# Shorter start-up of the chunk pipeline: a separate semaphore for the identity load, later weight waits on the tensor engine, earlier first broadcasts, and the D product of chunk 0 placed later on the scalar engine

A Trainium2 kernel in raw Bass, reviewed for correctness before it was run.

## The reference

~~~python
import numpy as np
import jax
import jax.numpy as jnp
def _softmax(x, axis=-1):
    return jax.nn.softmax(x, axis=axis)
def _gelu(x):
    return jax.nn.gelu(x, approximate=True)
def _silu(x):
    return jax.nn.silu(x)
def _sigmoid(x):
    return jax.nn.sigmoid(x)
def _layernorm(x, axis=-1, eps=1e-05):
    m = jnp.mean(x, axis=axis, keepdims=True)
    v = jnp.var(x, axis=axis, keepdims=True)
    return (x - m) / jnp.sqrt(v + eps)
def _scatter_add(tgt, idx, src, axis=0):
    return tgt.at[idx].add(src)
def _segment_sum(src, seg, n):
    return jax.ops.segment_sum(src, seg, n)
kernel_name = 'mk_cond_resid_d1_seqx_r2_e45556'
def setup_inputs(seed: int=0):
    np.random.seed(seed)
    _w = jnp.asarray
    def _rec_inputs():
        import jax
        import jax.numpy as jnp
        _rk = jax.random.key(seed)
        x = -0.0003929 + 0.9999 * jax.random.normal(jax.random.fold_in(_rk, 1), (4, 1024, 512), jnp.float32)
        _lenS = 1024 - jax.random.randint(jax.random.fold_in(_rk, 7), (4,), 0, max(1, 1024 // 4) + 1, jnp.int32)
        _lenS2 = 1024 - jax.random.randint(jax.random.fold_in(_rk, 8), (4,), 0, max(1, 1024 // 4) + 1, jnp.int32)
        cond_2048 = 0.00782532 + 1.00527 * jax.random.normal(jax.random.fold_in(_rk, 11), (4, 1024), jnp.float32)
        return (x, cond_2048)
    x, cond_2048 = _rec_inputs()
    def _L0_cond_setup():
        import jax, jax.numpy as jnp
        import numpy as np
        B, S, D_MODEL, D_INNER, D_STATE = (4, 2048, 512, 1024, 16)
        key = jax.random.key(seed)
        ks = jax.random.split(key, 12)
        inp = {'x': jax.random.normal(ks[0], (B, S, D_MODEL), jnp.float32), 't_emb': jax.random.normal(ks[1], (B, D_INNER), jnp.float32), 'W_in': jax.random.normal(ks[2], (2 * D_INNER, D_MODEL), jnp.float32) * 0.02, 'W_conv': jax.random.normal(ks[3], (D_INNER, 1, 4), jnp.float32) * 0.1, 'b_conv': jnp.zeros((D_INNER,), jnp.float32), 'ln_g': jnp.ones((D_INNER,), jnp.float32), 'ln_b': jnp.zeros((D_INNER,), jnp.float32), 'W_xproj': jax.random.normal(ks[4], (3 * D_STATE, D_INNER), jnp.float32) * 0.02, 'W_dt': jax.random.normal(ks[5], (D_STATE, D_STATE), jnp.float32) * 0.01, 'b_dt': jax.random.uniform(ks[6], (D_STATE,), jnp.float32) * 0.1, 'A_log': jax.random.normal(ks[7], (D_STATE,), jnp.float32) * 0.1, 'D': jnp.ones((D_INNER,), jnp.float32) * 0.1, 'W_out': jax.random.normal(ks[8], (D_MODEL, D_INNER), jnp.float32) * 0.02}
        return inp
    _L0_cond_all = _L0_cond_setup()
    _L0_cond_in = {k: v for k, v in _L0_cond_all.items() if k in ('W_in', 'W_conv', 'b_conv', 'ln_g', 'ln_b', 'W_xproj', 'W_dt', 'b_dt', 'A_log', 'D', 'W_out')}
    del _L0_cond_all
    return {'x': x, 'cond_2048': cond_2048, 'L0_cond_W_in': _L0_cond_in['W_in'], 'L0_cond_W_conv': _L0_cond_in['W_conv'], 'L0_cond_b_conv': _L0_cond_in['b_conv'], 'L0_cond_ln_g': _L0_cond_in['ln_g'], 'L0_cond_ln_b': _L0_cond_in['ln_b'], 'L0_cond_W_xproj': _L0_cond_in['W_xproj'], 'L0_cond_W_dt': _L0_cond_in['W_dt'], 'L0_cond_b_dt': _L0_cond_in['b_dt'], 'L0_cond_A_log': _L0_cond_in['A_log'], 'L0_cond_D': _L0_cond_in['D'], 'L0_cond_W_out': _L0_cond_in['W_out']}
def reference(x, cond_2048, L0_cond_W_in, L0_cond_W_conv, L0_cond_b_conv, L0_cond_ln_g, L0_cond_ln_b, L0_cond_W_xproj, L0_cond_W_dt, L0_cond_b_dt, L0_cond_A_log, L0_cond_D, L0_cond_W_out):
    import jax
    import jax.numpy as jnp
    def _L0_cond_ref(x, t_emb, W_in, W_conv, b_conv, ln_g, ln_b, W_xproj, W_dt, b_dt, A_log, D, W_out):
        import jax, jax.numpy as jnp
        import numpy as np
        B, S, D_MODEL, D_INNER, D_STATE = (4, 2048, 512, 1024, 16)
        d_inner = W_conv.shape[0]
        d_state = A_log.shape[0]
        xr, gate = jnp.split(x @ W_in.T, 2, axis=-1)
        xr = xr + t_emb[:, None, :]
        xc = jax.lax.conv_general_dilated(xr.transpose(0, 2, 1), W_conv, (1,), [(3, 0)], feature_group_count=d_inner, dimension_numbers=('NCH', 'OIH', 'NCH')) + b_conv[None, :, None]
        xc = jax.nn.silu(xc).transpose(0, 2, 1)
        mu = xc.mean(-1, keepdims=True)
        var = xc.var(-1, keepdims=True)
        xn = (xc - mu) / jnp.sqrt(var + 1e-05) * ln_g + ln_b
        Bm, Cm, dt = jnp.split(xn @ W_xproj.T, 3, axis=-1)
        dt = jnp.tanh(dt @ W_dt.T + b_dt) * 0.01
        A = -jnp.tanh(A_log)
        Ad = 1.0 + dt * A
        Bd = Bm * jnp.minimum(jnp.linalg.norm(xn, axis=-1, keepdims=True), 1.0)
        h0 = jnp.zeros((xn.shape[0], d_state, d_inner), xn.dtype)
        def step(h, inputs):
            ad, bd, xt, ct = inputs
            h = jnp.clip(h * ad[:, :, None] + bd[:, :, None] * xt[:, None, :], -10.0, 10.0)
            yt = jnp.einsum('bd,bdh->bh', ct, h)
            return (h, yt)
        _, ys = jax.lax.scan(step, h0, (Ad.transpose(1, 0, 2), Bd.transpose(1, 0, 2), xn.transpose(1, 0, 2), Cm.transpose(1, 0, 2)))
        y = ys.transpose(1, 0, 2) + D * xn
        return y * jax.nn.silu(gate) @ W_out.T
    x = x + _L0_cond_ref(x, cond_2048, L0_cond_W_in, L0_cond_W_conv, L0_cond_b_conv, L0_cond_ln_g, L0_cond_ln_b, L0_cond_W_xproj, L0_cond_W_dt, L0_cond_b_dt, L0_cond_A_log, L0_cond_D, L0_cond_W_out)
    return x
_drawn_inputs = setup_inputs
def setup_inputs(seed=0):
    import zlib
    import numpy as np
    out = dict(_drawn_inputs(seed))
    spreads = {'L0_cond_b_conv': (0.0, 0.1),
     'L0_cond_ln_g': (1.0, 0.2),
     'L0_cond_ln_b': (0.0, 0.1),
     'L0_cond_D': (0.10000000149011612, 0.6)}
    factors = {'L0_cond_W_dt': 8.0, 'L0_cond_b_dt': 8.0, 'L0_cond_A_log': 8.0}
    for name, (base, spread) in spreads.items():
        noise = np.random.default_rng([zlib.crc32(name.encode()), seed]).standard_normal(out[name].shape)
        drawn = base * np.exp(spread * noise) if base else spread * noise
        out[name] = jnp.asarray(drawn.astype(out[name].dtype))
    for name, factor in factors.items():
        out[name] = (out[name] * factor).astype(out[name].dtype)
    return out
~~~

## The kernel before

This version passed the check below.

~~~python
from contextlib import ExitStack
import concourse.bass as bass
from concourse import mybir
F32 = mybir.dt.float32
BF16 = mybir.dt.bfloat16
ALU = mybir.AluOpType
ACT = mybir.ActivationFunctionType
P = 128
B, S, DM, DI, NS = 4, 1024, 512, 1024, 16
TAPS = 4
T = 32
NCH = S // T
TOK = B * T
NT = DI // P
KC = DM // P
HALF = DI // 2
GRP = 16
NG = T // GRP
SLOTS = T // 4
RING = 16
XB = 4
SPLIT = 3
XROWS = 2 * SPLIT
XK = XROWS * 4 * B
FIRST, SECOND, LATE = 5, 8, 2
PRM_DMAS = 2 * B
EPS = 1e-5
LIM = 10.0
HIST = TAPS - 1
DMA = 16
XW = 3
V_AT = (3, 4, 6)
PR_AT = (24, 26, 27, 28, 29, 31)
STATS, XT, XR0, PROJ, TOK0, TOK1, XR1, GATE0, GATE1 = range(9)
V_BCONV, V_G, V_B, V_D, V_TEMB, V_ALL = TAPS, TAPS + 1, TAPS + 2, TAPS + 3, TAPS + 4, TAPS + 4 + B
def job(k, place):
    if isinstance(k, int):
        if k == -2:
            return (XT, XR0, XR1).index(place)
        if k == NCH - 2:
            return 9 * k + 12 + (STATS, PROJ, TOK0, TOK1, GATE0, GATE1).index(place)
    return k * 9 + (12 + place)
def job_bank(k, par, place):
    return job(k, place) % 2 if isinstance(k, int) else (par + place) % 2
def build(nc, x, vec, w_in, w_out, w_bc, w_dtx, w_dt, nvec, sel, ident, perm, mask, out):
    with ExitStack() as ctx:
        def sb(name, shape, dt=F32):
            return ctx.enter_context(nc.sbuf_tensor(name, shape, dt))
        def ps(name):
            return ctx.enter_context(nc.psum_tensor(name, [P, 512], F32))
        def sem(name):
            return ctx.enter_context(nc.semaphore(name))
        w_in_s = sb("w_in_s", [P, KC, 2 * DI])
        w_out_s = sb("w_out_s", [P, NT, DM])
        w_proj = sb("w_proj", [P, NT, 32, 3])
        w_dtx_s = sb("w_dtx_s", [NS, NT, P])
        w_dt_s = sb("w_dt_s", [NS, 32])
        vec_s = sb("vec_s", [P, NT, V_ALL])
        nvec_s = sb("nvec_s", [P, 2])
        neg_a = sb("neg_a", [P, 2])
        sel_s = sb("sel_s", [XK, 4, P], BF16)
        ident_s = sb("ident_s", [P, P])
        perm_s = sb("perm_s", [P, P])
        mask_s = sb("mask_s", [P, 8])
        mean_w = sb("mean_w", [P, 32])
        pick_w = sb("pick_w", [P, P])
        ones_w = sb("ones_w", [P, 32])
        zeros = sb("zeros", [P, T])
        conv_bias = sb("conv_bias", [P, NT, B])
        neg_w = sb("neg_w", [P, NT, TAPS])
        w_sum = sb("w_sum", [P, NT, 2])
        x_in = sb("x_in", [P, DM])
        x_t = sb("x_t", [P, 2, KC, TOK])
        taps = [sb(f"taps{q}", [P, 4, TAPS, B, HIST + T]) for q in range(2)]
        cv = [sb(f"cv{q}", [P, 512]) for q in range(2)]
        cv2 = sb("cv2", [P, 512])
        xn = sb("xn", [P, NT, TOK])
        sq = sb("sq", [P, NT, TOK])
        st = sb("st", [P, 3, TOK])
        st_part = sb("st_part", [P, 2 * TOK])
        rs = sb("rs", [P, 2, TOK])
        d_xn = [sb(f"d_xn{i}", [P, NT, TOK]) for i in range(2)]
        gate = [sb(f"gate{i}", [P, NT, TOK]) for i in range(2)]
        pr = sb("pr", [P, TOK])
        x_tok = [sb(f"x_tok{h}", [P, 512]) for h in range(2)]
        rem = sb("rem", [P, 512])
        parts = [sb(f"parts{h}", [P, SPLIT, 512], BF16) for h in range(2)]
        xs = [sb(f"xs{i}", [XK, T // 4, 512], BF16) for i in range(2)]
        prm = sb("prm", [P, 4, T])
        tmp = sb("tmp", [P, 4, T])
        prod = sb("prod", [P, 2, T])
        inv = sb("inv", [P, T])
        cp = sb("cp", [P, T])
        par = [sb(f"par{i}", [P, 3, T]) for i in range(2)]
        cw = [sb(f"cw{g}", [P, 4 * (4 * 32 + 8)]) for g in range(NG)]
        w = sb("w", [P, 512])
        g = sb("g", [P, RING, 512])
        y_row = [sb(f"y_row{i}", [P, 512]) for i in range(2)]
        y_sum = [sb(f"y_sum{i}", [P, 32, GRP]) for i in range(2)]
        yg = [sb(f"yg{i}", [P, NT * B, T]) for i in range(2)]
        x_res = sb("x_res", [P, DM])
        o_sb = [sb(f"o_sb{i}", [P, DM]) for i in range(2)]
        xb = [ps(f"xb{i}") for i in range(XB)]
        y_ps = ps("y_ps")
        a_ps = [ps(f"a_ps{i}") for i in range(2)]
        b_ps = ps("b_ps")
        first_loaded, second_loaded, late_loaded = sem("first_loaded"), sem("second_loaded"), sem("late_loaded")
        x_loaded, res_loaded, prm_loaded, xs_loaded, stored = (
            sem(n) for n in ("x_loaded", "res_loaded", "prm_loaded", "xs_loaded", "stored"))
        a_full, a_free, b_full = (sem(n) for n in ("a_full", "a_free", "b_full"))
        xt_ready, silu_done, sq_done = (sem(n) for n in ("xt_ready", "silu_done", "sq_done"))
        taps_free, conv_step, conv_done = ([sem(f"{n}{q}") for q in range(2)] for n in ("taps_free", "conv_step", "conv_done"))
        var_step, ln_step, ln_done, xn_ready, sq_n_done, dxn_ready, gate_ready = (
            sem(n) for n in ("var_step", "ln_step", "ln_done", "xn_ready", "sq_n_done", "dxn_ready", "gate_ready"))
        pr_ready, tok_ready, hi_ready, rem_ready, mid_ready, lo_ready = (
            sem(n) for n in ("pr_ready", "tok_ready", "hi_ready", "rem_ready", "mid_ready", "lo_ready"))
        th_ready, a_ready, prod_ready, inv_ready, par_ready, cp_ready, cw_ready = (
            sem(n) for n in ("th_ready", "a_ready", "prod_ready", "inv_ready", "par_ready", "cp_ready", "cw_ready"))
        x_bc, x_used, clipped, y_batch, y_rows, y_turned, y_summed, gated, out_rows, out_ready = (
            sem(n) for n in ("x_bc", "x_used", "clipped", "y_batch", "y_rows", "y_turned", "y_summed", "gated", "out_rows", "out_ready"))
        consts_set, w_dt_made, w_dt_ready, bias_step, bias_ready, cw_zero, a_made = (
            sem(n) for n in ("consts_set", "w_dt_made", "w_dt_ready", "bias_step", "bias_ready", "cw_zero", "a_made"))
        partial_full, partial_ready = sem("partial_full"), sem("partial_ready")
        bn_ready, u_ready, var_ready, std_ready, rstd_ready = (sem(n) for n in ("bn_ready", "u_ready", "var_ready", "std_ready", "rstd_ready"))
        def chan(jh):
            return (jh % 2) * HALF + (jh // 2) * P
        def chunks(eng, one):
            first = 3
            for k in range(-2, first):
                one(k, k % 2)
            turns = (NCH - 3 - first) // 2
            with eng.Fori(0, turns) as i:
                one(i * 2 + first, first % 2)
                one(i * 2 + (first + 1), (first + 1) % 2)
            for k in range(first + 2 * turns, NCH + 1):
                one(k, k % 2)
        def at(k, which):
            return isinstance(k, int) and k == which
        def has(k, lo, hi):
            return lo <= k <= hi if isinstance(k, int) else True
        def conv(eng, two, c, quad):
            eng.wait_ge(a_free, job(c - 2, (XR0, XR1)[quad]) + 1)
            if has(c, 1, NCH):
                eng.wait_ge(silu_done, c * 2 + (quad - 1))
            tp, total, step, n = taps[quad], cv[quad], conv_step[quad], c * 4
            by_tap = "p (a b t) -> p a b t"
            eng.tensor_tensor(total[:, :].rearrange(by_tap, a=4, b=B), tp[:, :, 0, :, 0:T], tp[:, :, 1, :, 1:1 + T], ALU.add).then_inc(step, 1)
            eng.tensor_tensor(two[:, :].rearrange(by_tap, a=4, b=B), tp[:, :, 2, :, 2:2 + T], tp[:, :, 3, :, 3:3 + T], ALU.add).then_inc(step, 1)
            eng.wait_ge(step, n + 2)
            eng.tensor_tensor(total[:, :], total[:, :], two[:, :], ALU.add).then_inc(step, 1)
            eng.tensor_copy(tp[:, :, :, :, 0:HIST].rearrange("p a k b t -> p (a k b) t"),
                            tp[:, :, :, :, T:T + HIST].rearrange("p a k b t -> p (a k b) t")).then_inc(taps_free[quad], 1)
            eng.wait_ge(step, n + 3)
            rows = total[:, :].rearrange("p (a t) -> p a t", t=T)
            eng.tensor_tensor(rows, rows, conv_bias[:, 4 * quad:4 * quad + 4, :].rearrange("p a b -> p (a b)").unsqueeze(2)
                              .to_broadcast([P, 16, T]), ALU.add).then_inc(step, 1)
            eng.wait_ge(step, n + 4)
            eng.sem_inc(conv_done[quad], 1)
        block = ctx.enter_context(nc.Block())
        @block.sync
        def _(sp):
            w_rows = w_in.rearrange("(c p) n -> p c n", p=P)
            quad_cols = [[slice(HALF * h + 2 * P * quad, HALF * h + 2 * P * (quad + 1)) for h in range(2)] for quad in range(2)]
            sp.dma_start(x_in[:, :], x[:, 0:T, :]).then_inc(x_loaded, DMA)
            for dst, src in ((ident_s[:, :], ident), (vec_s[:, :, :], vec), (nvec_s[:, :], nvec)):
                sp.dma_start(dst, src).then_inc(first_loaded, DMA)
            for cols in quad_cols[0]:
                sp.dma_start(w_in_s[:, :, cols], w_rows[:, :, cols]).then_inc(first_loaded, DMA)
            for cols in quad_cols[1]:
                sp.dma_start(w_in_s[:, :, cols], w_rows[:, :, cols]).then_inc(second_loaded, DMA)
            for dst, src in ((w_proj[:, :, :, :], w_bc), (w_dtx_s[:, :, :], w_dtx), (w_dt_s[:, :], w_dt),
                             (sel_s[:, :, :], sel), (perm_s[:, :], perm), (mask_s[:, :], mask)):
                sp.dma_start(dst, src).then_inc(second_loaded, DMA)
            for dst, src in ((w_in_s[:, :, DI:2 * DI], w_rows[:, :, DI:2 * DI]), (w_out_s[:, :, :], w_out)):
                sp.dma_start(dst, src).then_inc(late_loaded, DMA)
            def one(k, kp):
                np_ = (kp + 1) % 2
                def val(v):
                    return v if isinstance(v, int) else sp.snap(v)
                k0, k1, k2, steps = val(k), val(k + 1), val(k + 2), val(k * T)
                lo_h = [val(k * 2 + (3 + h)) for h in range(2)]
                turned = val(job(k, XT) + 1) if has(k, -2, NCH - 3) else None
                at_prev, at_this, at_next = val((k - 1) * T), val(k * T), val((k + 3) * T)
                if has(k, -2, NCH - 4):
                    sp.wait_ge(a_full, turned)
                    sp.dma_start(x_in[:, :], x[:, bass.ds(at_next, T), :]).then_inc(x_loaded, DMA)
                if has(k, -1, NCH - 2):
                    sp.wait_ge(pr_ready, k2)
                    for b in range(B):
                        sp.dma_start(prm[32 * b:32 * b + 32, 0:3, :], pr[0:96, T * b:T * b + T]).then_inc(prm_loaded, DMA)
                        sp.dma_start(prm[32 * b:32 * b + 32, 3, :], pr[96:P, T * b:T * b + T]).then_inc(prm_loaded, DMA)
                    if has(k, 1, NCH):
                        sp.wait_ge(x_bc, steps)
                    for h in range(2):
                        sp.wait_ge(lo_ready, lo_h[h])
                        wide = xs[np_][:, :, :].ap[0][0]
                        for part in range(SPLIT):
                            rows = bass.AP(tensor=xs[np_][:, :, :].tensor, offset=(2 * part + h) * wide,
                                           ap=[[XROWS * wide, 4 * B], [512, T // 4], [1, 512]])
                            sp.dma_start(rows, parts[h][:, part, :]).then_inc(xs_loaded, DMA)
                if has(k, 1, NCH):
                    sp.wait_ge(out_ready, k0)
                    sp.dma_start(out[:, bass.ds(at_prev, T), :], o_sb[np_][:, :]).then_inc(stored, DMA)
                if has(k, 0, NCH - 1):
                    sp.dma_start(x_res[:, :], x[:, bass.ds(at_this, T), :]).then_inc(res_loaded, DMA)
            chunks(sp, one)
            sp.wait_ge(stored, DMA * NCH)
        @block.tensor
        def _(pe):
            def open_job(k, place):
                n = job(k, place)
                if not isinstance(n, int) or n >= 2:
                    pe.wait_ge(a_free, n - 1)
            def in_quad(k, kp, chunk_par, place, quad, col0, s):
                if s == 0:
                    open_job(k, place)
                jh = 4 * quad + s
                for c in range(KC):
                    mm = pe.matmul(a_ps[job_bank(k, kp, place)][:, TOK * s:TOK * s + TOK],
                                   w_in_s[:, c, col0 + chan(jh):col0 + chan(jh) + P],
                                   x_t[:, chunk_par, c, :], start=(c == 0), stop=(c == KC - 1))
                if s == 3:
                    mm.then_inc(a_full, 1)
            def x_transpose(k, kp):
                open_job(k, XT)
                pe.wait_ge(x_loaded, (k + 3) * DMA)
                for c in range(KC):
                    mm = pe.transpose(a_ps[job_bank(k, kp, XT)][:, TOK * c:TOK * c + TOK],
                                      x_in[:, P * c:P * c + P], ident_s[:, :])
                mm.then_inc(a_full, 1)
            def bring_x(k, kp, t):
                q = t // (T // 4)
                if isinstance(k, int) and k == 0 and t < XB:
                    pass
                else:
                    pe.wait_ge(x_used, k * T + (t - XB + 1))
                pe.matmul(xb[t % XB][:, :], sel_s[:, q, :], xs[kp][:, t % (T // 4), :],
                          start=True, stop=True).then_inc(x_bc, 1)
            def contract(k, slot):
                grp, r = slot // 4, slot % 4
                pe.wait_ge(clipped, k * T + 4 * slot + 4)
                if r == 0:
                    if grp == 0:
                        pe.wait_ge(cw_ready, k * 2 + 1)
                    else:
                        pe.wait_ge(cw_ready, k * 2 + 2)
                    if not (isinstance(k, int) and k == 0 and grp == 0):
                        pe.wait_ge(y_rows, k * 2 + grp)
                for c in range(4):
                    t = 4 * slot + c
                    s = 4 * r + c
                    mm = pe.matmul(y_ps[32 * c:32 * c + 32, :], cw[grp][:, 32 * s:32 * s + 32], g[:, t % RING, :],
                                   start=(r == 0), stop=(r == 3), tile_position=(0, 32 * c))
                mm.then_inc(y_batch, 1)
            def y_turn(k, grp):
                pe.wait_ge(y_rows, k * 2 + (grp + 1))
                if grp == 1:
                    pe.wait_ge(y_turned, k * 2 + 1)
                elif not (isinstance(k, int) and k == 0):
                    pe.wait_ge(out_rows, k)
                for j in range(4):
                    mm = pe.transpose(b_ps[:, P * j:P * j + P], y_row[grp][:, P * j:P * j + P], perm_s[:, :])
                mm.then_inc(b_full, 1)
            def out_part(k, kp, quarter):
                if quarter == 0:
                    pe.wait_ge(gated, k * 2 + 2)
                jh = quarter
                mm = pe.matmul(b_ps[:, :], yg[kp][:, B * jh:B * jh + B, :], w_out_s[:, jh, :],
                               start=(jh == 0), stop=(jh == NT - 1))
                if jh == NT - 1:
                    mm.then_inc(b_full, 1)
            def stats_partial(k, kp):
                open_job(k, STATS)
                if at(k, -1):
                    pe.wait_ge(consts_set, 1)
                pe.wait_ge(sq_done, k * 2 + 4)
                for part, src in ((0, xn), (1, sq)):
                    for jh in range(NT):
                        c = jh % 4
                        mm = pe.matmul(a_ps[job_bank(k, kp, STATS)][32 * c:32 * c + 32, TOK * part:TOK * part + TOK],
                                       mean_w[:, :], src[:, jh, :], start=(jh < 4), stop=(jh >= 4), tile_position=(0, 32 * c))
                mm.then_inc(partial_full, 1)
            def stats_total(k, kp):
                pe.wait_ge(partial_ready, k + 2)
                pe.matmul(a_ps[job_bank(k, kp, STATS)][:, 2 * TOK:4 * TOK], pick_w[:, :], st_part[:, :],
                          start=True, stop=True).then_inc(a_full, 1)
            def project(k, kp, part):
                if part == 0:
                    open_job(k, PROJ)
                    pe.wait_ge(sq_n_done, k * 2 + 4)
                    if at(k, -1):
                        pe.wait_ge(w_dt_ready, 1)
                for jh in range(4 * part, 4 * part + 4):
                    for kind in range(4):
                        lhs = w_cols[:, jh, 32 * kind:32 * kind + 32] if kind < 3 else ones_w[:, :]
                        mm = pe.matmul(a_ps[job_bank(k, kp, PROJ)][32 * kind:32 * kind + 32, 0:TOK], lhs,
                                       (xn if kind < 3 else sq)[:, jh, :], start=(jh == 0), stop=(jh == NT - 1),
                                       tile_position=(0, 32 * kind))
                if part == 1:
                    mm.then_inc(a_full, 1)
            w_cols = w_proj[:, :, :, :].rearrange("p a s k -> p a (s k)")
            def to_tokens(k, kp, h):
                place = (TOK0, TOK1)[h]
                open_job(k, place)
                for j in range(4):
                    mm = pe.transpose(a_ps[job_bank(k, kp, place)][:, P * j:P * j + P], xn[:, 2 * j + h, :], ident_s[:, :])
                mm.then_inc(a_full, 1)
            pe.wait_ge(first_loaded, FIRST * DMA)
            def one(k, kp):
                np_ = (kp + 1) % 2
                scan, front1, front2 = has(k, 0, NCH - 1), has(k, -2, NCH - 3), has(k, -1, NCH - 2)
                back = has(k, 1, NCH)
                for slot in range(SLOTS):
                    for s in range(4):
                        t = 4 * slot + s
                        if scan:
                            if t + XB - 1 < T:
                                bring_x(k, kp, t + XB - 1)
                        if t + XB - 1 >= T and has(k, -1, NCH - 2):
                            if t + XB - 1 == T:
                                pe.wait_ge(xs_loaded, (k + 2) * (2 * SPLIT * DMA))
                            bring_x(k + 1, np_, t + XB - 1 - T)
                        if s == 1:
                            if slot == 0 and back:
                                contract(k - 1, SLOTS - 1)
                            if slot > 0 and scan:
                                contract(k, slot - 1)
                        if slot == 0 and s == 0 and front2:
                            stats_partial(k, kp)
                        if slot == 0 and s == 2 and front2:
                            stats_total(k, kp)
                        if slot == 0 and s == 3 and front1:
                            x_transpose(k, kp)
                        if slot == 1 and s == 0 and back:
                            y_turn(k - 1, 1)
                        if slot == 1 and front1:
                            if s == 0:
                                pe.wait_ge(xt_ready, k + 3)
                            in_quad(k, kp, kp, XR0, 0, 0, s)
                        if slot in (2, 5) and back:
                            out_part(k - 1, np_, 4 * (slot == 5) + s)
                        if slot == 3 and s < 2 and front2:
                            project(k, kp, s)
                        if slot == 3 and s >= 2 and front2:
                            to_tokens(k, kp, s - 2)
                        if slot == 4 and s == 0 and at(k, -2):
                            pe.wait_ge(second_loaded, SECOND * DMA)
                        if slot == 5 and s == 0 and at(k, -2):
                            for jh in range(NT):
                                mm = pe.matmul(b_ps[:, 32 * jh:32 * jh + 32], w_dtx_s[:, jh, :], w_dt_s[:, :], start=True, stop=True)
                            mm.then_inc(w_dt_made, 1)
                        if slot == 6 and s == 0 and at(k, -1):
                            pe.wait_ge(late_loaded, LATE * DMA)
                        if slot == 4 and front1:
                            in_quad(k, kp, kp, XR1, 1, 0, s)
                        if slot == 6 and front2:
                            in_quad(k, kp, np_, GATE0, 0, DI, s)
                        if slot == 6 and s == 3 and scan:
                            y_turn(k, 0)
                        if slot == 7 and front2:
                            in_quad(k, kp, np_, GATE1, 1, DI, s)
            chunks(pe, one)
        @block.scalar
        def _(act):
            def take(k, kp, place):
                act.wait_ge(a_full, job(k, place) + 1)
                return a_ps[job_bank(k, kp, place)]
            def start():
                act.wait_ge(first_loaded, FIRST * DMA)
                act.activation(neg_a[:, 0:1], nvec_s[:, 0:1], ACT.Tanh).then_inc(a_made, 1)
                act.wait_ge(a_made, 1)
                act.activation(neg_a[:, 1:2], neg_a[:, 0:1], ACT.Copy, scale=-0.01).then_inc(a_made, 1)
                act.wait_ge(a_made, 2)
            def gates(k, kp, place, quad, chunk_par):
                src = take(k, kp, place)
                if has(k, 1, NCH):
                    act.wait_ge(gated, k * 2)
                act.activation(gate[chunk_par][:, 4 * quad:4 * quad + 4, :].rearrange("p a b -> p (a b)"), src[:, :],
                               ACT.Silu).then_inc(a_free, 1)
            def rows_out(k, grp):
                act.wait_ge(y_batch, k * SLOTS + 4 * (grp + 1))
                if has(k, 1, NCH):
                    act.wait_ge(b_full, k * 3 - (2 if grp == 0 else 1))
                act.activation(y_row[grp][:, :], y_ps[:, :], ACT.Copy).then_inc(y_rows, 1)
            def turned_out(k, grp):
                act.wait_ge(b_full, k * 3 + (grp + 1))
                if has(k, 1, NCH):
                    act.wait_ge(gated, k * 2 + (grp - 1))
                act.activation(y_sum[grp][:, :, :].rearrange("p a t -> p (a t)"), b_ps[:, :], ACT.Copy).then_inc(y_turned, 1)
            def product_out(k, kp):
                act.wait_ge(b_full, k * 3 + 3)
                if has(k, 1, NCH):
                    act.wait_ge(stored, k * DMA)
                act.activation(o_sb[kp][:, :], b_ps[:, :], ACT.Copy).then_inc(out_rows, 1)
            def silu(c, quad):
                act.wait_ge(conv_done[quad], c + 1)
                part = xn[:, 4 * quad:4 * quad + 4, :].rearrange("p a b -> p (a b)")
                act.activation(part, cv[quad][:, :], ACT.Silu).then_inc(silu_done, 1)
                act.wait_ge(silu_done, c * 2 + (quad + 1))
                act.activation(sq[:, 4 * quad:4 * quad + 4, :].rearrange("p a b -> p (a b)"), part,
                               ACT.Square).then_inc(sq_done, 1)
            def tap_products(k, kp, quad):
                src = take(k, kp, (XR0, XR1)[quad])
                act.wait_ge(taps_free[quad], k + 3)
                for d in range(4):
                    for tap in range(TAPS):
                        last = act.activation(taps[quad][:, d, tap, :, HIST:HIST + T],
                                              src[:, TOK * d:TOK * d + TOK].rearrange("p (b t) -> p b t", b=B),
                                              ACT.Copy, scale=vec_s[:, 4 * quad + d, tap:tap + 1])
                last.then_inc(a_free, 1)
            def one(k, kp):
                np_ = (kp + 1) % 2
                scan, front1, front2 = has(k, 0, NCH - 1), has(k, -2, NCH - 3), has(k, -1, NCH - 2)
                back = has(k, 1, NCH)
                if at(k, -1):
                    start()
                if front2:
                    act.wait_ge(partial_full, k + 2)
                    bank = a_ps[job_bank(k, kp, STATS)]
                    act.activation(st_part[:, :], bank[:, 0:2 * TOK], ACT.Copy).then_inc(partial_ready, 1)
                if back:
                    rows_out(k - 1, 1)
                if front2:
                    src = take(k, kp, STATS)
                    act.activation(st[:, 0, :], src[:, 2 * TOK:3 * TOK], ACT.Copy)
                    act.activation(st[:, 1, :], src[:, 2 * TOK:3 * TOK], ACT.Square)
                    act.activation(st[:, 2, :], src[:, 3 * TOK:4 * TOK], ACT.Copy, bias=EPS).then_inc(a_free, 1)
                if front1:
                    src = take(k, kp, XT)
                    act.activation(x_t[:, kp, :, :].rearrange("p a b -> p (a b)"), src[:, :], ACT.Copy).then_inc(xt_ready, 1)
                    act.wait_ge(xt_ready, k + 3)
                    act.sem_inc(a_free, 1)
                if front2:
                    act.wait_ge(var_ready, k + 2)
                    act.activation(rs[:, 1, :], rs[:, 0, :], ACT.Sqrt).then_inc(std_ready, 1)
                if back:
                    turned_out(k - 1, 1)
                if front2:
                    for quad in range(2):
                        act.wait_ge(ln_done, k * 2 + (3 + quad))
                        for jh in range(4 * quad, 4 * quad + 4):
                            last = act.activation(xn[:, jh, :], xn[:, jh, :], ACT.Identity, bias=vec_s[:, jh, V_B:V_B + 1],
                                                  scale=vec_s[:, jh, V_G:V_G + 1])
                        last.then_inc(xn_ready, 1)
                        act.wait_ge(xn_ready, k * 2 + (3 + quad))
                        act.activation(sq[:, 4 * quad:4 * quad + 4, :].rearrange("p a b -> p (a b)"),
                                       xn[:, 4 * quad:4 * quad + 4, :].rearrange("p a b -> p (a b)"),
                                       ACT.Square).then_inc(sq_n_done, 1)
                if front1:
                    tap_products(k, kp, 0)
                if front2:
                    src = take(k, kp, PROJ)
                    if has(k, 0, NCH):
                        act.wait_ge(prm_loaded, (k + 1) * (PRM_DMAS * DMA))
                    act.activation(pr[:, :], src[:, 0:TOK], ACT.Copy).then_inc(pr_ready, 1)
                    act.wait_ge(pr_ready, k + 2)
                    act.sem_inc(a_free, 1)
                    for h in range(2):
                        src = take(k, kp, (TOK0, TOK1)[h])
                        if has(k, 0, NCH):
                            act.wait_ge(lo_ready, k * 2 + (h + 1))
                            act.wait_ge(xs_loaded, (k + 1) * (2 * SPLIT * DMA))
                        act.activation(x_tok[h][:, :], src[:, :], ACT.Copy).then_inc(tok_ready, 1)
                        act.activation(parts[h][:, 0, :], src[:, :], ACT.Copy).then_inc(hi_ready, 1)
                        act.wait_ge(hi_ready, k * 2 + (3 + h))
                        act.wait_ge(tok_ready, k * 2 + (3 + h))
                        act.sem_inc(a_free, 1)
                    if has(k, 1, NCH):
                        act.wait_ge(y_summed, k * 2)
                    for jh in range(NT):
                        last = act.activation(d_xn[np_][:, jh, :], xn[:, jh, :], ACT.Copy, scale=vec_s[:, jh, V_D:V_D + 1])
                    last.then_inc(dxn_ready, 1)
                if scan:
                    rows_out(k, 0)
                if front2:
                    for h in range(2):
                        act.wait_ge(rem_ready, k * 2 + (3 + h))
                        act.activation(parts[h][:, 1, :], x_tok[h][:, :], ACT.Copy).then_inc(mid_ready, 1)
                    act.wait_ge(prm_loaded, (k + 2) * (PRM_DMAS * DMA))
                    act.activation(tmp[:, 2, :], prm[:, 2, :], ACT.Tanh, bias=nvec_s[:, 1:2]).then_inc(th_ready, 1)
                    act.wait_ge(th_ready, k + 2)
                    act.activation(tmp[:, 3, :], tmp[:, 2, :], ACT.Copy, scale=neg_a[:, 1:2], bias=1.0).then_inc(a_ready, 1)
                    act.activation(tmp[:, 1, :], prm[:, 3, :], ACT.Sqrt).then_inc(bn_ready, 1)
                if front1:
                    tap_products(k, kp, 1)
                if back:
                    product_out(k - 1, np_)
                if front1:
                    silu(k + 2, 0)
                if scan:
                    turned_out(k, 0)
                if front1:
                    silu(k + 2, 1)
                if front2:
                    gates(k, kp, GATE0, 0, np_)
                    gates(k, kp, GATE1, 1, np_)
            chunks(act, one)
        @block.vector
        def _(dve):
            dve.memset(pick_w[:, :], 0.0).then_inc(bias_step, 1)
            dve.wait_ge(bias_step, 1)
            for c in range(4):
                dve.memset(pick_w[32 * c:32 * c + 1, :], 1.0)
            dve.memset(mean_w[:, :], 1.0 / DI)
            dve.memset(zeros[:, :], 0.0)
            dve.memset(g[:, RING - 1, :], 0.0)
            dve.memset(ones_w[:, :], 1.0).then_inc(consts_set, 1)
            dve.wait_ge(first_loaded, FIRST * DMA)
            w_v = vec_s[:, :, 0:TAPS]
            dve.tensor_scalar(neg_w[:, :, :], w_v, -1.0, None, ALU.mult).then_inc(bias_step, 1)
            dve.tensor_tensor(w_sum[:, :, :], w_v[:, :, 0:2], w_v[:, :, 2:4], ALU.add).then_inc(bias_step, 1)
            dve.wait_ge(bias_step, 3)
            for quad in range(2):
                for d in range(4):
                    jh = 4 * quad + d
                    for b in range(B):
                        last = dve.tensor_scalar(taps[quad][:, d, :, b, 0:HIST],
                                                 neg_w[:, jh, :].unsqueeze(2).to_broadcast([P, TAPS, HIST]),
                                                 vec_s[:, jh, V_TEMB + b:V_TEMB + b + 1], None, ALU.mult)
                last.then_inc(taps_free[quad], 1)
            dve.tensor_tensor(w_sum[:, :, 0:1], w_sum[:, :, 0:1], w_sum[:, :, 1:2], ALU.add).then_inc(bias_step, 1)
            dve.wait_ge(bias_step, 4)
            temb = vec_s[:, :, V_TEMB:V_TEMB + B]
            dve.tensor_tensor(conv_bias[:, :, :], temb, w_sum[:, :, 0:1].to_broadcast([P, NT, B]), ALU.mult).then_inc(bias_step, 1)
            dve.wait_ge(bias_step, 5)
            dve.tensor_tensor(conv_bias[:, :, :], conv_bias[:, :, :], vec_s[:, :, V_BCONV:V_BCONV + 1].to_broadcast([P, NT, B]),
                              ALU.add).then_inc(bias_ready, 1)
            def variance(k, piece):
                if piece == 0:
                    dve.wait_ge(a_free, job(k, STATS) + 1)
                    dve.tensor_tensor(rs[:, 0, :], st[:, 2, :], st[:, 1, :], ALU.subtract).then_inc(var_step, 1)
                elif piece == 1:
                    dve.wait_ge(var_step, k + 2)
                    dve.tensor_scalar(rs[:, 0, :], rs[:, 0, :], EPS, None, ALU.max).then_inc(var_ready, 1)
                else:
                    dve.wait_ge(std_ready, k + 2)
                    dve.reciprocal(rs[:, 1, :], rs[:, 1, :]).then_inc(rstd_ready, 1)
            def run_prod(k, kp, piece):
                if piece == 0:
                    dve.wait_ge(a_ready, k + 1)
                    first = isinstance(k, int) and k == 0
                    dve.tensor_tensor_scan(prod[:, kp, :], tmp[:, 3, :], zeros[:, :],
                                           1.0 if first else prod[:, (kp + 1) % 2, T - 1:T], ALU.mult, ALU.add).then_inc(prod_ready, 1)
                elif piece == 1:
                    dve.wait_ge(prod_ready, k + 1)
                    dve.reciprocal(inv[:, :], prod[:, kp, :]).then_inc(inv_ready, 1)
                elif piece == 2:
                    dve.wait_ge(bn_ready, k + 1)
                    dve.scalar_tensor_tensor(out=tmp[:, 0, :], in0=tmp[:, 1, :], scalar=1.0, in1=prm[:, 0, :],
                                             op0=ALU.min, op1=ALU.mult).then_inc(u_ready, 1)
                elif piece == 3:
                    dve.wait_ge(inv_ready, k + 1)
                    dve.tensor_scalar(par[kp][:, 1, :], inv[:, :], LIM, None, ALU.mult)
                elif piece == 4:
                    dve.tensor_scalar(par[kp][:, 2, :], inv[:, :], -LIM, None, ALU.mult)
                else:
                    dve.wait_ge(u_ready, k + 1)
                    dve.tensor_tensor(par[kp][:, 0, :], tmp[:, 0, :], inv[:, :], ALU.mult).then_inc(par_ready, 1)
            def one(k, kp):
                np_ = (kp + 1) % 2
                if not has(k, 0, NCH - 1):
                    if at(k, -2):
                        dve.wait_ge(second_loaded, SECOND * DMA)
                        dve.wait_ge(w_dt_made, 1)
                        dve.tensor_copy(w_proj[:, :, :, 2], b_ps[:, 0:32 * NT].rearrange("p (a b) -> p a b", b=32)).then_inc(w_dt_ready, 1)
                        dve.wait_ge(bias_ready, 1)
                        conv(dve, w, 0, 1)
                    if at(k, -1):
                        for piece in range(3):
                            variance(k, piece)
                        conv(dve, w, 1, 0)
                        for piece in range(6):
                            run_prod(0, 0, piece)
                    return
                first = isinstance(k, int) and k == 0
                for t in range(T):
                    if t % XW == 0:
                        dve.wait_ge(x_bc, k * T + min(t + XW, T))
                    if first and t == 0:
                        dve.wait_ge(par_ready, k + 1)
                    if not (first and t == 0):
                        dve.wait_ge(clipped, k * T + t)
                    dve.scalar_tensor_tensor(out=w[:, :], in0=xb[t % XB][:, :], scalar=par[kp][:, 0, t:t + 1],
                                             in1=g[:, (t - 1) % RING, :], op0=ALU.mult, op1=ALU.add).then_inc(x_used, 1)
                    if has(k, 0, NCH - 2):
                        if t in V_AT:
                            variance(k, V_AT.index(t))
                        if t in PR_AT:
                            run_prod(k + 1, np_, PR_AT.index(t))
                    dve.wait_ge(x_used, k * T + (t + 1))
                    dve.tensor_scalar(g[:, t % RING, :], w[:, :], par[kp][:, 1, t:t + 1], par[kp][:, 2, t:t + 1],
                                      ALU.min, ALU.max).then_inc(clipped, 1)
            chunks(dve, one)
        @block.gpsimd
        def _(pool):
            for i in range(NG):
                last = pool.memset(cw[i][:, :], 0.0)
            last.then_inc(cw_zero, 1)
            pool.wait_ge(cw_zero, 1)
            pool.wait_ge(bias_ready, 1)
            pool.wait_ge(second_loaded, SECOND * DMA)
            def turn_gate(k, kp, grp):
                pool.wait_ge(y_turned, k * 2 + (grp + 1))
                sl = slice(GRP * grp, GRP * grp + GRP)
                if grp == 0:
                    pool.wait_ge(dxn_ready, k + 1)
                pool.tensor_tensor(y_sum[grp][:, :, :], y_sum[grp][:, :, :],
                                   d_xn[kp][:, :, :].rearrange("p a (b t) -> p (a b) t", t=T)[:, :, sl], ALU.add).then_inc(y_summed, 1)
                pool.wait_ge(y_summed, k * 2 + (grp + 1))
                pool.wait_ge(a_free, job(k - 1, GATE1) + 1)
                if has(k, 2, NCH):
                    pool.wait_ge(b_full, k * 3 - 3)
                pool.tensor_tensor(yg[kp][:, :, sl], y_sum[grp][:, :, :],
                                   gate[kp][:, :, :].rearrange("p a (b t) -> p (a b) t", t=T)[:, :, sl],
                                   ALU.mult).then_inc(gated, 1)
            def add_x(k, kp):
                pool.wait_ge(out_rows, k + 1)
                pool.wait_ge(res_loaded, (k + 1) * DMA)
                pool.tensor_tensor(o_sb[kp][:, :], o_sb[kp][:, :], x_res[:, :], ALU.add).then_inc(out_ready, 1)
            def c_weights(k, grp):
                if grp == 0:
                    pool.wait_ge(cp_ready, k + 1)
                if has(k, 1, NCH):
                    pool.wait_ge(y_batch, k * SLOTS - (4 if grp == 0 else 0))
                dst = cw[grp][:, :].rearrange("p (r v) -> p r v", r=4)[:, :, 0:4 * 32]
                dst = dst.rearrange("p r (c m) -> p r c m", c=4)[:, :, :, 0:8]
                src = cp[:, GRP * grp:GRP * grp + GRP].rearrange("p (r c) -> p r c", c=4).unsqueeze(3).to_broadcast([P, 4, 4, 8])
                m = mask_s[:, :].unsqueeze(1).unsqueeze(1).to_broadcast([P, 4, 4, 8])
                pool.tensor_tensor(dst, src, m, ALU.mult).then_inc(cw_ready, 1)
            def center(k):
                pool.wait_ge(a_free, job(k, STATS) + 1)
                for quad in range(2):
                    part = xn[:, 4 * quad:4 * quad + 4, :]
                    pool.tensor_tensor(part, part, st[:, 0:1, :].to_broadcast([P, 4, TOK]), ALU.subtract).then_inc(ln_step, 1)
            def scale(k):
                pool.wait_ge(rstd_ready, k + 2)
                for quad in range(2):
                    part = xn[:, 4 * quad:4 * quad + 4, :]
                    pool.wait_ge(ln_step, k * 2 + (3 + quad))
                    pool.tensor_tensor(part, part, rs[:, 1:2, :].to_broadcast([P, 4, TOK]), ALU.mult).then_inc(ln_done, 1)
            def splits(k):
                for h in range(2):
                    pool.wait_ge(hi_ready, k * 2 + (3 + h))
                    pool.wait_ge(tok_ready, k * 2 + (3 + h))
                    pool.tensor_tensor(x_tok[h][:, :], x_tok[h][:, :], parts[h][:, 0, :], ALU.subtract).then_inc(rem_ready, 1)
                for h in range(2):
                    pool.wait_ge(mid_ready, k * 2 + (3 + h))
                    pool.tensor_tensor(parts[h][:, 2, :], x_tok[h][:, :], parts[h][:, 1, :], ALU.subtract).then_inc(lo_ready, 1)
            def params_b(k, np_):
                pool.wait_ge(prod_ready, k + 2)
                if has(k, 0, NCH):
                    pool.wait_ge(cw_ready, k * 2 + 2)
                pool.tensor_tensor(cp[:, :], prm[:, 1, :], prod[:, np_, :], ALU.mult).then_inc(cp_ready, 1)
            def one(k, kp):
                np_ = (kp + 1) % 2
                scan, front1, front2 = has(k, 0, NCH - 1), has(k, -2, NCH - 3), has(k, -1, NCH - 2)
                if front2:
                    center(k)
                if has(k, 1, NCH):
                    turn_gate(k - 1, np_, 1)
                if scan:
                    c_weights(k, 1)
                if front2:
                    scale(k)
                if has(k, 0, NCH - 3):
                    conv(pool, cv2, k + 2, 0)
                if at(k, -2):
                    conv(pool, cv2, 0, 0)
                if front2:
                    splits(k)
                    params_b(k, np_)
                    c_weights(k + 1, 0)
                if has(k, -1, NCH - 3):
                    conv(pool, cv2, k + 2, 1)
                if has(k, 1, NCH):
                    add_x(k - 1, np_)
                if scan:
                    turn_gate(k, kp, 0)
            chunks(pool, one)
def kernel(x, cond_2048, L0_cond_W_in, L0_cond_W_conv, L0_cond_b_conv, L0_cond_ln_g, L0_cond_ln_b, L0_cond_W_xproj,
           L0_cond_W_dt, L0_cond_b_dt, L0_cond_A_log, L0_cond_D, L0_cond_W_out):
    import ml_dtypes
    import numpy as np
    import concourse.bacc as bacc
    from concourse.bass_utils import run_bass_kernel_spmd
    def tiles(a):
        a = np.asarray(a)
        return np.ascontiguousarray(a.reshape(2, 4, P, -1).transpose(2, 1, 0, 3)).reshape(P, NT, -1)
    w_x = np.asarray(L0_cond_W_xproj)
    bc = tiles(w_x[0:2 * NS].T).reshape(P, NT, 2, NS).transpose(0, 1, 3, 2)
    bc = np.concatenate([bc, np.zeros((P, NT, NS, 1), np.float32)], axis=3)
    dtx = w_x[2 * NS:3 * NS].reshape(NS, 2, 4, P).transpose(0, 2, 1, 3).reshape(NS, NT, P)
    w_dt_t = np.asarray(L0_cond_W_dt).T
    vec = np.concatenate([tiles(L0_cond_W_conv), tiles(L0_cond_b_conv), tiles(L0_cond_ln_g), tiles(L0_cond_ln_b),
                          tiles(L0_cond_D), tiles(np.asarray(cond_2048).T)], axis=2)
    nvec = np.stack([np.tile(np.asarray(L0_cond_A_log), 8), np.tile(np.asarray(L0_cond_b_dt), 8)], axis=1)
    p = np.arange(P)
    batch, half = p // 32, p // 16 % 2
    row = np.arange(XK)
    row_batch, row_q, row_half = row // (4 * XROWS), row // XROWS % 4, row % 2
    sel = ((row_batch[:, None, None] == batch) & (row_half[:, None, None] == half)
           & (row_q[:, None, None] == np.arange(4)[:, None])).astype(ml_dtypes.bfloat16)
    mask = (np.arange(8)[None, :] == (half * 4 + batch)[:, None]).astype(np.float32)
    step_r, step_c, yh, yb = p // 8 % 4, p // 32, p // 4 % 2, p % 4
    perm = (np.arange(P)[None, :] == (yh * 64 + yb * 16 + 4 * step_r + step_c)[:, None]).astype(np.float32)
    arrays = {
        "x_d": np.asarray(x), "vec_d": vec, "w_in_d": np.asarray(L0_cond_W_in).T, "w_out_d": tiles(np.asarray(L0_cond_W_out).T),
        "w_bc_d": np.concatenate([bc, bc], axis=2), "w_dtx_d": dtx,
        "w_dt_d": np.concatenate([w_dt_t, w_dt_t], axis=1), "nvec_d": nvec, "sel_d": sel, "ident_d": np.eye(P, dtype=np.float32),
        "perm_d": perm, "mask_d": mask,
    }
    arrays = {n: np.ascontiguousarray(a) for n, a in arrays.items()}
    nc = bacc.Bacc("TRN2", target_bir_lowering=False, num_devices=1)
    aps = [nc.dram_tensor(n, a.shape, mybir.dt.from_np(a.dtype), kind="ExternalInput").ap() for n, a in arrays.items()]
    out = nc.dram_tensor("out_d", (B, S, DM), F32, kind="ExternalOutput").ap()
    build(nc, *aps, out)
    r = run_bass_kernel_spmd(nc, [arrays], core_ids=[0])
    return r.results[0]["out_d"]
~~~

## The change

The change shortens the pipeline fill before the first scan step. The tensor engine transposes the first x chunk as soon as x and the identity matrix are in, and waits for the first weights only before the first projection. In the last fill trip it issues the first three x broadcasts ahead of the gate matmuls, so that the vector engine can begin the scan sooner. The scalar engine postpones the D product of chunk 0 until after the work that the scan's first step needs.

~~~diff
--- before.py
+++ after.py
@@ -21,9 +21,9 @@
 XB = 4
 SPLIT = 3
 XROWS = 2 * SPLIT
 XK = XROWS * 4 * B
-FIRST, SECOND, LATE = 5, 8, 2
+FIRST, SECOND, LATE = 4, 8, 2
 PRM_DMAS = 2 * B
 EPS = 1e-5
 LIM = 10.0
 HIST = TAPS - 1
@@ -103,9 +103,9 @@
         xb = [ps(f"xb{i}") for i in range(XB)]
         y_ps = ps("y_ps")
         a_ps = [ps(f"a_ps{i}") for i in range(2)]
         b_ps = ps("b_ps")
-        first_loaded, second_loaded, late_loaded = sem("first_loaded"), sem("second_loaded"), sem("late_loaded")
+        ident_loaded, first_loaded, second_loaded, late_loaded = sem("ident_loaded"), sem("first_loaded"), sem("second_loaded"), sem("late_loaded")
         x_loaded, res_loaded, prm_loaded, xs_loaded, stored = (
             sem(n) for n in ("x_loaded", "res_loaded", "prm_loaded", "xs_loaded", "stored"))
         a_full, a_free, b_full = (sem(n) for n in ("a_full", "a_free", "b_full"))
         xt_ready, silu_done, sq_done = (sem(n) for n in ("xt_ready", "silu_done", "sq_done"))
@@ -161,9 +161,10 @@
         def _(sp):
             w_rows = w_in.rearrange("(c p) n -> p c n", p=P)
             quad_cols = [[slice(HALF * h + 2 * P * quad, HALF * h + 2 * P * (quad + 1)) for h in range(2)] for quad in range(2)]
             sp.dma_start(x_in[:, :], x[:, 0:T, :]).then_inc(x_loaded, DMA)
-            for dst, src in ((ident_s[:, :], ident), (vec_s[:, :, :], vec), (nvec_s[:, :], nvec)):
+            sp.dma_start(ident_s[:, :], ident).then_inc(ident_loaded, DMA)
+            for dst, src in ((vec_s[:, :, :], vec), (nvec_s[:, :], nvec)):
                 sp.dma_start(dst, src).then_inc(first_loaded, DMA)
             for cols in quad_cols[0]:
                 sp.dma_start(w_in_s[:, :, cols], w_rows[:, :, cols]).then_inc(first_loaded, DMA)
             for cols in quad_cols[1]:
@@ -222,8 +223,10 @@
                 if s == 3:
                     mm.then_inc(a_full, 1)
             def x_transpose(k, kp):
                 open_job(k, XT)
+                if at(k, -2):
+                    pe.wait_ge(ident_loaded, DMA)
                 pe.wait_ge(x_loaded, (k + 3) * DMA)
                 for c in range(KC):
                     mm = pe.transpose(a_ps[job_bank(k, kp, XT)][:, TOK * c:TOK * c + TOK],
                                       x_in[:, P * c:P * c + P], ident_s[:, :])
@@ -304,9 +307,8 @@
                 open_job(k, place)
                 for j in range(4):
                     mm = pe.transpose(a_ps[job_bank(k, kp, place)][:, P * j:P * j + P], xn[:, 2 * j + h, :], ident_s[:, :])
                 mm.then_inc(a_full, 1)
-            pe.wait_ge(first_loaded, FIRST * DMA)
             def one(k, kp):
                 np_ = (kp + 1) % 2
                 scan, front1, front2 = has(k, 0, NCH - 1), has(k, -2, NCH - 3), has(k, -1, NCH - 2)
                 back = has(k, 1, NCH)
@@ -315,9 +317,13 @@
                         t = 4 * slot + s
                         if scan:
                             if t + XB - 1 < T:
                                 bring_x(k, kp, t + XB - 1)
-                        if t + XB - 1 >= T and has(k, -1, NCH - 2):
+                        if at(k, -1) and t == 6 * 4:
+                            pe.wait_ge(xs_loaded, 2 * SPLIT * DMA)
+                            for first in range(XB - 1):
+                                bring_x(0, 0, first)
+                        if t + XB - 1 >= T and has(k, 0, NCH - 2):
                             if t + XB - 1 == T:
                                 pe.wait_ge(xs_loaded, (k + 2) * (2 * SPLIT * DMA))
                             bring_x(k + 1, np_, t + XB - 1 - T)
                         if s == 1:
@@ -335,8 +341,10 @@
                             y_turn(k - 1, 1)
                         if slot == 1 and front1:
                             if s == 0:
                                 pe.wait_ge(xt_ready, k + 3)
+                                if at(k, -2):
+                                    pe.wait_ge(first_loaded, FIRST * DMA)
                             in_quad(k, kp, kp, XR0, 0, 0, s)
                         if slot in (2, 5) and back:
                             out_part(k - 1, np_, 4 * (slot == 5) + s)
                         if slot == 3 and s < 2 and front2:
@@ -398,8 +406,14 @@
                 act.activation(part, cv[quad][:, :], ACT.Silu).then_inc(silu_done, 1)
                 act.wait_ge(silu_done, c * 2 + (quad + 1))
                 act.activation(sq[:, 4 * quad:4 * quad + 4, :].rearrange("p a b -> p (a b)"), part,
                                ACT.Square).then_inc(sq_done, 1)
+            def times_d(k, np_):
+                if has(k, 1, NCH):
+                    act.wait_ge(y_summed, k * 2)
+                for jh in range(NT):
+                    last = act.activation(d_xn[np_][:, jh, :], xn[:, jh, :], ACT.Copy, scale=vec_s[:, jh, V_D:V_D + 1])
+                last.then_inc(dxn_ready, 1)
             def tap_products(k, kp, quad):
                 src = take(k, kp, (XR0, XR1)[quad])
                 act.wait_ge(taps_free[quad], k + 3)
                 for d in range(4):
@@ -464,13 +478,10 @@
                         act.activation(parts[h][:, 0, :], src[:, :], ACT.Copy).then_inc(hi_ready, 1)
                         act.wait_ge(hi_ready, k * 2 + (3 + h))
                         act.wait_ge(tok_ready, k * 2 + (3 + h))
                         act.sem_inc(a_free, 1)
-                    if has(k, 1, NCH):
-                        act.wait_ge(y_summed, k * 2)
-                    for jh in range(NT):
-                        last = act.activation(d_xn[np_][:, jh, :], xn[:, jh, :], ACT.Copy, scale=vec_s[:, jh, V_D:V_D + 1])
-                    last.then_inc(dxn_ready, 1)
+                    if not at(k, -1):
+                        times_d(k, np_)
                 if scan:
                     rows_out(k, 0)
                 if front2:
                     for h in range(2):
@@ -482,8 +493,10 @@
                     act.activation(tmp[:, 3, :], tmp[:, 2, :], ACT.Copy, scale=neg_a[:, 1:2], bias=1.0).then_inc(a_ready, 1)
                     act.activation(tmp[:, 1, :], prm[:, 3, :], ACT.Sqrt).then_inc(bn_ready, 1)
                 if front1:
                     tap_products(k, kp, 1)
+                if at(k, -1):
+                    times_d(k, np_)
                 if back:
                     product_out(k - 1, np_)
                 if front1:
                     silu(k + 2, 0)
~~~

## The check

The check is the build for the chip, then a run in the instruction-level simulator with its race detector on. The run must end, and the outputs must be finite and agree with the reference within bounds. The ways it can end:

A. it passes
B. a data race: two accesses to the same memory (SBUF, PSUM or DRAM) that nothing orders, a PSUM bank conflict among them
C. a semaphore race: a wait that different increments can meet, or an increment or clear that is not ordered with a wait and can change what the wait sees
D. deadlock or hang: instructions wait on each other for ever, whether the build finds the cycle, the simulator stops, or the run times out
E. NaN or inf turns up in an output or on the way
F. wrong values: finite, but they differ from the reference by more than the check allows
G. a read of memory that was never written or still holds another tile's data, or an access out of bounds
H. the build refuses the kernel: no space, an operand or instruction that the hardware rules do not allow, or a check of the builder such as low-precision accumulation
I. the chip stops the program with an error

## The review, before the run

**Load counts.** `ident_loaded` gets one DMA (16) and the tensor engine waits for `DMA`. `first_loaded` now gets vec, nvec and two quad-0 column blocks, which is 4 × 16 and matches `FIRST = 4`. Every wait on it asks for the full total, so no partial count can satisfy it. `SECOND` and `LATE` are unchanged.

**Removed start-up wait on PE.** At k=-2, slot 0 issues only `x_transpose`, which needs `x_in` and `ident_s`, and both are waited for. The first read of `w_in_s` is `in_quad(... XR0 ...)` in slot 1, after `pe.wait_ge(first_loaded, FIRST * DMA)`. `to_tokens` reads `ident_s` later on the same engine.

**Engines that leaned on that wait.** At k=-2 the scalar engine reads `vec_s` in `tap_products`, before its own `start()`. It first takes `a_full` for XR0, which PE raises after the `first_loaded` wait, so the order survives. The earlier XT copy reads only PSUM. The vector engine has its own `first_loaded` wait. GpSimd waits for `bias_ready` and `second_loaded`.

**Early broadcasts.** At k=-1, t=24, PE waits for `xs_loaded >= 96` and issues `bring_x(0, 0, 0..2)`. The old code used `xs[np_]` with np_=0 at k=-1, so the buffer is the same. The condition `has(k, 0, NCH - 2)` stops a second issue in slot 7. `x_bc` therefore still gets 3 + 29 = 32 increments for chunk 0. Banks `xb[0..2]` have no earlier user, and the broadcast of t=4 waits for `x_used >= 1`. `sel_s` was covered by `second_loaded` at k=-2.

**Deadlock from the earlier block.** `xs_loaded` needs `lo_ready` 1 and 2. Those need `mid_ready`, `rem_ready`, TOK0/TOK1 (PE slot 3), PROJ (slot 3) and XT (slot 0). Scalar raises `mid_ready` before its second `tap_products`. SP waits only for `a_full >= 5`, `pr_ready >= 1` and `lo_ready`. Nothing in the chain needs slot 6 or 7 of PE, so there is no cycle. The job order on `a_full` and `a_free` is unchanged (3 to 11 for k=-1).

**xs reuse.** Chunk 1 goes to `xs[1]`. `xs[0]` is rewritten at k=1 only after `x_bc >= 32`. The k=0 transfers cannot feed the wait for 96, because scalar at k=0 waits for 96 before `hi_ready` rises again.

**Earlier scan.** The vector engine may now run t=0..2 before the gate matmuls. It reads `xb`, `par[0]` and `g[:, RING - 1]`, and writes `w` and `g[0..2]`. Its own conv with `w` ended with a step wait, and `par_ready` is waited for. At t=3 it needs `x_bc >= 6`, which comes from PE at k=0.

**Moved D product.** `times_d(-1, 0)` still reads the normalised `xn` of chunk 0. Nothing between the old and new positions writes `xn`. The increments of `dxn_ready` stay at one per trip, and GpSimd waits for `k + 1`.

**Least trusted place.** In the old order, the wait on `th_ready` (a later scalar instruction) completed the D-product reads before `silu(1, 0)` overwrote `xn[:, 0:4]`. At k=-1 that wait now precedes `times_d`. Only `conv_done[0] >= 2` stands before the SiLU, and it does not depend on `times_d`. What remains is a read followed by a write on the same engine. The Trainium skill's page on the tensor engine calls the scalar queue strict FIFO. Four D products on tiles 4..7 also lie between the last read of tiles 0..3 and the write. The second half is covered by the wait on `silu_done`. Stale reads on one engine are documented for read-after-write, not for this direction. A detector that demands a semaphore even here would report it; the code's own waits between overlapping writes (`bias_step`, `cw_zero`) leave some doubt.

**Numerics, shapes, space.** No arithmetic, dtype or tile size changes, and one extra semaphore brings the total to about 65, against the 256 on the core, of which some are reserved.

A 0.74, B 0.17, C 0.02, D 0.03, E 0.01, F 0.01, G 0.01, H 0.005, I 0.005.

Forecast: A

## The result

The version failed with a data race.

~~~text
RaceCondition: Single-core race (core 0)
WRITE(xn) without proper synchronization with prior op READ(xn) which is Activation instruction #98, but this WRITE is only synchronized with Activation instructions through #79.
Prior Instruction I-2849 : ACT Activation out=[dt.float32@d_xn0_set:[[1024, 128], [1, 128]]] in=[dt.float32@xn_set:[[1024, 128], [1, 128]], 0, dt.float32@vec_s_set+7:[[96, 128], [1, 1]], 0] func=ActivationFunctionType.Copy 
Current Instruction I-2858 : ACT Activation wait:S[conv_done0]>=2 out=[dt.float32@xn_set:[[1024, 128], [1, 512]]] in=[dt.float32@cv0_set:[[512, 128], [1, 512]], 0, 1, 0] func=ActivationFunctionType.Silu  update:S[silu_done]++1
~~~

## The repair

A later version passed the same check. Against the failing version:

~~~diff
--- before.py
+++ after.py
@@ -496,6 +496,7 @@
                     tap_products(k, kp, 1)
                 if at(k, -1):
                     times_d(k, np_)
+                    act.wait_ge(dxn_ready, 1)
                 if back:
                     product_out(k - 1, np_)
                 if front1:
~~~

## Why

The race lies between the moved `times_d(k, np_)` and `silu(k + 2, 0)`, both on the scalar engine, in the trip k=-1. `times_d` reads all eight tiles of `xn` for chunk 0. `silu(1, 0)` then writes `xn[:, 0:4]` for chunk 1. Nothing between them waits for the reads to finish.

Counting ACT activations from the start, leaving out waits and bare `sem_inc`, gives the tool's numbers:

- Trip k=-2 has 1 copy to `x_t`, 16 + 16 tap products and 2 + 2 in the two `silu` calls: #1 to #37.
- Trip k=-1 opens with 2 in `start()`, 1 for `st_part`, 3 for `st`, 1 for `x_t`, 1 square root and 10 for the normalisation: up to #55.
- Then come 16 tap products (#71), `pr` (#72), 4 token copies (#76) and 2 `mid` copies (#78).
- The Tanh that raises `th_ready` is #79. The copy into `tmp[:, 3, :]` and the square root are #80 and #81.
- The second `tap_products` is #82 to #97.
- `times_d` is #98 to #105, and the SiLU is #106.

The message names the read as #98, which is `jh = 0`: its scale is `vec_s_set+7`, and `V_D` is 7. It says the write is ordered only through #79. That is the Tanh, reached by `act.wait_ge(th_ready, k + 2)`.

The SiLU's own wait, `conv_done0>=2`, adds nothing. The vector engine's conv for c=1, quad 0 waits for `a_free >= 6` (job 5, XR0 of k=-1), raised by #71, and for `silu_done >= 1`, raised by #34. Both come before #79.

In the earlier version the D product stood before the `mid` copies, at #77 to #84, and the Tanh was #87. The wait on `th_ready` therefore also covered the D product. The change carried it past that wait at k=-1 only. Trips from k=0 on keep the old order, and with it the cover.

The repair adds `act.wait_ge(dxn_ready, 1)` directly after `times_d`. `dxn_ready` is raised once per `times_d`, by its last product (#105), and k=-1 holds the first call. The value 1 therefore means that all eight reads are done. This is a real ordering of read before write, not a silencing of the check. It is the repair's only line, and the repaired version passed. It cannot close a cycle, because the increment it waits for stands earlier on the same engine and needs nothing after it.

`silu(1, 1)`, which writes tiles 4 to 7, already stands behind the wait for `silu_done >= 3` inside `silu(1, 0)`, raised by #106 and so after `times_d`. The early broadcasts and the split load semaphores have no part in the report, and they passed unchanged in the repaired version.

What the new wait costs in time is not run.

## On a chip

Whether a chip would be harmed is not settled by anything shown. The Trainium skill's PSUM page calls the scalar engine's queue strict FIFO, and by the code seven more products stand between the reported read and the write, so a late read of `xn` looks unlikely. The stale data that the skill's Vector engine page measured on one engine is read-after-write, not this write-after-read, so the report may be the checker's objection alone.

## The review in hindsight

The review found the exact place and mechanism under "Least trusted place": `th_ready` used to cover the reads, the move took them past it, and `conv_done[0] >= 2` does not depend on `times_d`. It gave B only 0.17 and forecast A.

"What remains is a read followed by a write on the same engine" was right; the step that went wrong was to close it with the strict FIFO queue and the four D products in between. It took issue order, and distance in the queue, for an ordering the detector accepts. Neither is a semaphore wait.

The code pointed the other way. The vector engine waits on `bias_step` between two memsets that overlap in `pick_w`. GpSimd waits on `cw_zero` before it writes into `cw` again. Those are same-engine pairs, a write after a write, in which no data passes. The review cited both and left them as "some doubt". Together with the missing edge that the review had itself worked out, they should have made B the forecast.

## What to carry to other kernels

When instructions move along one engine's stream, look for the waits they used to precede. A wait placed for another purpose, here `th_ready`, may have been the only thing ordering an earlier read before a later overwrite. For each moved read, find the next write of the same bytes and name a semaphore wait or an explicit drain between them that covers the read. In this checker, program order on one engine did not count as that ordering, even for a read followed by a write.
